# A change to a kernel

A Trainium2 kernel in raw Bass. Each change is traced through the code before it is run; then its result is given, and at the end why.

## The inputs

From the reference program:

~~~python
kernel_name = 'mk_decoder_preln_d2_seqx_r8_51af06'
~~~

The reference program's inputs, by name, type and shape:

~~~text
x: float32 [32, 128, 128]
ctx_1024: float32 [32, 128, 128]
itok_S_0_31: int32 [128]
L0_attn_W_DQ: float32 [64, 8]
L0_attn_W_UQ: float32 [8, 64]
L0_attn_W_DKV: float32 [128, 8]
L0_attn_W_UKV: float32 [16, 128]
L0_attn_W_QR: float32 [64, 8]
L0_attn_W_KR: float32 [64, 8]
L0_attn_W_O: float32 [8, 8]
L0_attn_q_norm_w: float32 [8]
L0_attn_k_norm_w: float32 [8]
L0_xattn_Wq: float32 [128, 128]
L0_xattn_Wkv: float32 [128, 16]
L0_xattn_Wc: float32 [128, 128]
L0_ffn_wf: float32 [128, 128]
L0_ffn_uf: float32 [128, 128]
L0_ffn_bf: float32 [128]
L0_ffn_wi: float32 [128, 128]
L0_ffn_ui: float32 [128, 128]
L0_ffn_bi: float32 [128]
L0_ffn_wc: float32 [128, 128]
L0_ffn_uc: float32 [128, 128]
L0_ffn_bc: float32 [128]
L0_ffn_wo: float32 [128, 128]
L0_ffn_uo: float32 [128, 128]
L0_ffn_bo: float32 [128]
L0_ffn_in_c: float32 [128]
L1_attn_Wq: float32 [128, 128]
L1_attn_bq: float32 [128]
L1_attn_Wk: float32 [128, 128]
L1_attn_bk: float32 [128]
L1_attn_Wv: float32 [128, 128]
L1_attn_bv: float32 [128]
L1_attn_Wp: float32 [128, 128]
L1_attn_bp: float32 [128]
L1_attn_Wo: float32 [128, 128]
L1_attn_bo: float32 [128]
L1_attn_u: float32 [1, 16, 1, 8]
L1_attn_v: float32 [1, 16, 1, 8]
L1_ffn_w_gate: float32 [16, 128]
L1_ffn_w1_e: float32 [16, 64, 128]
L1_ffn_w3_e: float32 [16, 64, 128]
L1_ffn_w2_e: float32 [16, 128, 64]
L1_ffn_w1_s: float32 [128, 128]
L1_ffn_w3_s: float32 [128, 128]
L1_ffn_w2_s: float32 [128, 128]
~~~

## The kernel

This version passes the check below. Parts that the changes do not touch are left out, as marked.

~~~python
from contextlib import ExitStack
import concourse.bass as bass
from concourse import mybir
F32 = mybir.dt.float32
BF16 = mybir.dt.bfloat16
I32 = mybir.dt.int32
ALU = mybir.AluOpType
ACT = mybir.ActivationFunctionType
AX = mybir.AxisListType
NB, S, D = 32, 128, 128
H, HD = 16, 8
R, PT = 4, 4
GW = 32
# ... lines 14 to 17 left out
STACK, USED = 64, 48
LEFT_SLOTS = ((0, 3, 1), (3, 2, 1), (5, 1, 1))
# ... lines 20 to 25 stand in the diff
EX, FW = 16, 64
TILES = EX * FW // 128 + 1
class Phase:
    pass
def wait(eng, sem, count):
    if isinstance(count, int) and count <= 0:
        return
    eng.wait_ge(sem, count)
def at(i, n=1):
    return bass.ds(i, n)
MANY = 99
def body_pairs(eng, body, tail=1):
    body(0, 0, NB - 1)
    body(1, 1, NB - 2)
    with eng.Fori(1, NB // 2 - tail) as pair:
        b = pair * 2
        body(b, 0, MANY)
# ... lines 43 to 48 stand in the diff
    body(1, 1, groups - 2)
    with eng.Fori(1, groups // 2 - 1) as pair:
        g = pair * 2
        body(g, 0, MANY)
        body(g + 1, 1, MANY)
    body(groups - 2, 0, 1)
    body(groups - 1, 1, 0)
def decoder(nc, t, out):
    with ExitStack() as ctx:
        def sb(name, shape, dt=F32):
            return ctx.enter_context(nc.sbuf_tensor(name, shape, dt))
        def sems(prefix, names):
            return [ctx.enter_context(nc.semaphore(f"{prefix}_{n}")) for n in names.split()]
        X = sb("X", [S, NB, D])
        consts = sb("consts", [128, C_END])
        ident = consts[:, C_ID:C_ID + 128]
        identb = sb("identb", [128, 128], BF16)
        causal4 = sb("causal4", [128, PT, 128], BF16)
        psum = ctx.enter_context(nc.psum_tensor("psum", [128, 8, 512], F32))
        bank = [psum[:, i, :] for i in range(8)]
# ... lines 69 to 76 left out
        xnT = sb("xnT", [D, S])
        squares = sb("squares", [S, 2 * H, HD])
# ... lines 79 to 84 stand in the diff
        kT = sb("kT", [128, 2, H // 2, S], BF16)
        values = sb("values", [S, 2, H, GW])
        outT = sb("outT", [128, R, S])
        negmax = sb("negmax", [S, 2, PT])
        probs = sb("probs", [S, 2, PT, S])
        probsT = sb("probsT", [S, 2, PT, S])
        recip = sb("recip", [S, H])
        attn = sb("attn", [S, 1, H, HD])
# ... lines 93 to 106 left out
        attnT = sb("attnT", [H * HD, S])
        stacks = sb("stacks", [S, 3, H, STACK], BF16)
        staged = sb("staged", [S, 3, H, HD])
        rest = sb("rest", [S, H, HD])
        v_stage = sb("v_stage", [S, 2, H, HD])
        KEYS = 192
        ctxT = sb("ctxT", [D, NB, S])
        w_qx = sb("w_qx", [D, D])
# ... lines 115 to 128 stand in the diff
        cell0 = sb("cell0", [D, 1])
        half_bias = sb("half_bias", [D, 2])
# ... lines 131 to 134 left out
        seqT = sb("seqT", [D, NB, S])
# ... lines 136 to 146 left out
        summed = sb("summed", [S, 2, PT, S])
# ... lines 148 to 152 left out
        xn4 = sb("xn4", [S, 4, D])
        itok = sb("itok", [1, S], I32)
# ... lines 155 to 160 stand in the diff
        w_down = sb("w_down", [128, TILES, D])
        spread = yT[0:3 * EX, 0:TILES - 1, :]
        spreadb = sb("spreadb", [3 * EX, TILES - 1, 128], BF16)
        xT = summed[:, :, :, :]
        scores4 = sb("scores4", [S, 4, EX])
        top = sb("top", [S, 4, 4, 2, 2])
# ... lines 167 to 188 left out
        k0 = Phase()
# ... lines 190 to 192 left out
        [A.proj, A.sq, A.ms, A.mse, A.rr, A.qn, A.qtop, A.kn1, A.kn2, A.kn, A.ktop, A.split, A.vst, A.v,
         A.qT_ps, A.qT, A.kT_ps, A.kT, A.s, A.mx, A.p, A.pT_ps, A.pT, A.o, A.oT, A.oT_ps, A.rec, A.on, A.x] = sems(
            "a", "proj sq ms mse rr qn qtop kn1 kn2 kn ktop split vst v qT_ps qT kT_ps kT s mx p pT_ps pT o "
            "oT oT_ps rec on x")
        norm = sems("norm", "stats aggr var rstd xn xnT_ps xnT")
        def share_norm(q, base):
            q.base = base
            q.stats, q.aggr, q.var, q.rstd, q.xn, q.xnT_ps, q.xnT = norm
        share_norm(A, 0)
        A.summed, A.mixed, A.out_free, A.attn_free = A.s, A.p, A.on, A.x
        A.scores, A.prob_bank, A.out_bank = quads[0:2], bank[2:4], bank[4]
# ... lines 204 to 218 stand in the diff
        share_norm(C, 2 * NB)
        C.ln_bank = bank[2]
        STEP_GROUPS = NB // 4
        C.gate_bank = bank[0:2]
        C.h_bank, C.hT_bank = bank[4:6], bank[6:8]
        P = Phase()
        [P.proj, P.q2, P.q, P.k, P.split, P.vst, P.v, P.bias, P.q2T_ps, P.q2T, P.qT_ps, P.qT, P.kT_ps, P.kT,
         P.e, P.es, P.s, P.add, P.mx, P.p, P.pT_ps, P.pT, P.o, P.oT, P.oT_ps, P.rec, P.on, P.aT_ps, P.aT,
         P.y, P.x, P.bqs, P.zeroed, P.pos, P.skewed, P.placed] = sems(
# ... lines 228 to 230 left out
        def operand_slots(which):
            return RIGHT_SLOTS if which == K else LEFT_SLOTS
        def splits(n, which=0):
            return SPLIT_STEPS * (3 * n + which + 1)
        P.summed, P.mixed, P.out_free, P.attn_free = P.add, P.p, P.x, P.aT_ps
        P.score_bank = quads[0:2]
# ... lines 237 to 242 stand in the diff
        share_norm(E, 3 * NB + NB // 4)
        E.ln_bank = bank[5]
        E.y_bank, E.turn_bank = bank[0:2], bank[2:4]
# ... lines 246 to 292 left out
        F.combine_bank, F.y_bank, F.ln_bank, F.gate_bank = bank[4], bank[5], bank[6], bank[7]
# ... lines 294 to 300 left out
        def ln_stats(dve, q, b, prev):
# ... lines 302 to 312 left out
        def turn_xn(pe, q, n, free, free_count):
            wait(pe, q.xn, q.base + n + 1)
            wait(pe, free, free_count)
            pe.transpose(q.ln_bank[:, 0:S], xn[:, 0, :], ident).then_inc(q.xnT_ps, 1)
        def save_xnT(act, q, n, dst, free, free_count):
            wait(act, q.xnT_ps, q.base + n + 1)
            wait(act, free, free_count)
            act.activation(dst, q.ln_bank[:, 0:S], ACT.Copy).then_inc(q.xnT, 1)
        def split_heads(pool, which, slots, sem, count, begin):
            src, stack = staged[:, which, :, :], stacks[:, which, :, :].rearrange("s h (t d) -> s h t d", d=HD)
            def part(i):
                first, n, step = slots[i]
# ... lines 325 to 337 left out
        def part_slots(which, slots, i):
            first, n, step = slots[i]
            return stacks[:, which, :, :].rearrange("s h (t d) -> s h t d", d=HD)[:, :, first:first + (n - 1) * step + 1:step, :]
        def first_part(act, which, slots, src, sem):
            n = slots[0][1]
            act.activation(part_slots(which, slots, 0), src.unsqueeze(2).broadcast_to([S, H, n, HD]), ACT.Copy).then_inc(sem, 1)
        def other_parts(dve, which, slots, sem, count):
            wait(dve, sem, count)
            dve.tensor_tensor(rest[:, :, :], staged[:, which, :, :], part_slots(which, slots, 0)[:, :, 0, :], ALU.subtract).then_inc(sem, 1)
            wait(dve, sem, count + 1)
            n = slots[1][1]
            dve.tensor_copy(part_slots(which, slots, 1), rest[:, :, :].unsqueeze(2).broadcast_to([S, H, n, HD])).then_inc(sem, 1)
            wait(dve, sem, count + 2)
            dve.tensor_tensor(part_slots(which, slots, 2)[:, :, 0, :], rest[:, :, :], part_slots(which, slots, 1)[:, :, 0, :],
                              ALU.subtract).then_inc(sem, 1)
        def turn_stack(pe, q, which, sem):
            turned = q.head_bank.bitcast(BF16).rearrange("k (t s) -> k t s", s=S)
            for t in range(H // 2):
                last = pe.transpose(turned[:, t, :], stacks[:, which, 2 * t:2 * t + 2, :].rearrange("s h k -> s (h k)"), identb[:, :])
            last.then_inc(sem, 1)
        def save_stack(act, q, ps, sem, dst, n, free=None, free_count=0):
            wait(act, ps, n + 1)
            if free is not None:
                wait(act, free, free_count)
# ... lines 362 to 384 stand in the diff
            wait(pool, q.xn, q.base + n)
            pool.tensor_tensor(out=rstd[:, :], in0=vareps[:, :], in1=minus_half[:, 0:1], op=ALU.pow).then_inc(q.rstd, 1)
        def ln_apply(dve, q, b, n):
            wait(dve, q.rstd, q.base + n + 1)
            wait(dve, q.xnT_ps, q.base + n)
            dve.tensor_scalar(xn[:, :, :], X[:, at(b), :], meanvar[:, 0:1], rstd[:, 0:1],
                              ALU.subtract, ALU.mult).then_inc(q.xn, 1)
        def row_max(dve, q, n, r):
            wait(dve, q.summed, n * R + r + 1)
            wait(dve, q.p, n * R + r - 1)
            scores = q.scores[r % 2]
# ... lines 396 to 400 left out
        def exps(act, q, n, r):
            wait(act, q.mx, n * R + r + 1)
            wait(act, q.pT_ps, n * R + r - 1)
            for p in range(PT):
                last = act.activation(probs[:, r % 2, p, :], q.scores[r % 2][:, p, :], ACT.Exp,
                                      bias=negmax[:, r % 2, p:p + 1], scale=1.0)
            last.then_inc(q.p, 1)
        def turn_probs(pe, q, n, r):
            wait(pe, q.mixed, n * R + r + 1)
            wait(pe, q.pT, n * R + r - 1)
            for p in range(PT):
                last = pe.transpose(q.prob_bank[r % 2][:, p * S:(p + 1) * S], q.probs[:, r % 2, p, :], ident)
            last.then_inc(q.pT_ps, 1)
        def save_probsT(dve, q, n, r):
            wait(dve, q.pT_ps, n * R + r + 1)
            wait(dve, q.o, n * R + r - 1)
            dve.tensor_copy(probsT[:, r % 2, :, :].rearrange("s p k -> s (p k)"), q.prob_bank[r % 2]).then_inc(q.pT, 1)
        def weigh_values(pe, q, n, par, r):
# ... lines 419 to 427 left out
        def save_outT(act, q, n):
            wait(act, q.o, (n + 1) * R)
            wait(act, q.oT_ps, n)
            act.activation(outT[:, :, :].rearrange("k r s -> k (r s)"), q.out_bank, ACT.Copy).then_inc(q.oT, 1)
# ... lines 432 to 436 left out
        def normalise(dve, q, n, denominators=None):
            turned = q.out_bank.rearrange("s (h k) -> s h k", h=H)
# ... lines 439 to 461 left out
        def _(sp):
# ... lines 463 to 518 left out
            for g in range(NG):
                sp.wait_ge(F.x, g + 1)
                sp.dma_start(out[4 * g:4 * g + 4].rearrange("b s d -> s b d"), X[:, 4 * g:4 * g + 4, :]).then_inc(done.out, 16)
            sp.wait_ge(done.out, 16 * NG)
        @block.gpsimd
        def _(pool):
            pool.dma_start(X[:, :, :], t["x"].rearrange("b s d -> s b d")).then_inc(ld.x, 16)
            pool.memset(stacks[:, :, :, :], 0.0).then_inc(k0.zero, 1)
            pool.memset(values[:, :, :, :], 0.0).then_inc(k0.ones, 1)
            pool.wait_ge(k0.ones, 1)
# ... lines 529 to 535 stand in the diff
                wait(pool, A.mse, n + 1)
# ... lines 537 to 540 left out
            def residual(n):
                wait(pool, A.on, n + 1)
                pool.tensor_tensor(out=X[:, at(n), :], in0=X[:, at(n), :],
                                   in1=attn[:, :, :, :].rearrange("s a h d -> s a (h d)"), op=ALU.add).then_inc(A.x, 1)
            def place_v(n, par):
                wait(pool, A.vst, n + 1)
                wait(pool, A.o, (n - 1) * R)
                pool.sem_inc(k0.carry, 1)
# ... lines 549 to 559 left out
            for n in range(3):
                ln_rstd(pool, A, n)
# ... lines 562 to 564 left out
                    place_v(0, 0)
# ... lines 566 to 594 stand in the diff
                ln_group_rstd(pool, C, 0)
                with pool.Fori(1, STEP_GROUPS) as g:
                    ln_group_rstd(pool, C, g)
            recurrence()
            def relative_attention():
                def place_v(n, par):
                    wait(pool, P.vst, n + 1)
                    wait(pool, P.o, (n - 1) * R)
                    pool.tensor_tensor(out=values[:, par, :, 0:HD], in0=v_stage[:, par, :, :],
                                       in1=bias_rows[:, 4, :].rearrange("s (h d) -> s h d", h=H), op=ALU.add).then_inc(P.v, 1)
# ... lines 605 to 608 left out
                def split(n, which):
# ... lines 610 to 671 left out
        def _(dve):
# ... lines 673 to 705 left out
            def query_parts(n):
                wait(dve, A.qtop, n + 1)
                other_parts(dve, QUERY, LEFT_SLOTS, A.split, 6 * n)
# ... lines 709 to 766 left out
            row_max(dve, A, 0, 0)
# ... lines 768 to 828 stand in the diff
                def cell(s):
                    wait(dve, C.f, s + 1)
                    dve.scalar_tensor_tensor(out=keep[:, :], in0=gates[:, 0, :], scalar=1.0, in1=cell2[:, :],
                                             op0=ALU.add, op1=ALU.mult).then_inc(C.keep, 1)
                    wait(dve, C.c, s + 1)
                    dve.scalar_tensor_tensor(out=fresh[:, :], in0=gates[:, 1, :], scalar=1.0, in1=gates[:, 2, :],
                                             op0=ALU.add, op1=ALU.mult).then_inc(C.fresh, 1)
                    wait(dve, C.fresh, s + 1)
                    dve.scalar_tensor_tensor(out=cell2[:, :], in0=keep[:, :], scalar=0.5, in1=fresh[:, :],
                                             op0=ALU.mult, op1=ALU.add).then_inc(C.cell, 1)
                dve.wait_ge(ld.g, LOADS_C)
                dve.tensor_scalar(uc[:, :, :], uc[:, :, :], 0.5, None, ALU.mult).then_inc(C.scaled, 1)
                dve.tensor_scalar(half_bias[:, :], gate_bias[:, 0:2], 0.5, None, ALU.mult).then_inc(C.scaled, 1)
# ... lines 842 to 874 left out
            def relative_attention():
                proj = P.ln_bank[:, 128:512].rearrange("s (w h d) -> s w h d", w=3, h=H)
                def rows(i):
# ... lines 878 to 1088 left out
        def _(act):
# ... lines 1090 to 1128 left out
            for n in range(3):
# ... lines 1130 to 1134 left out
                if n == 0:
                    top_key(0)
                    save_stack(act, A, A.qT_ps, A.qT, qT[:, 0, :, :], 0)
                    save_stack(act, A, A.kT_ps, A.kT, kT[:, 0, :, :], 0)
            exps(act, A, 0, 0)
# ... lines 1140 to 1202 stand in the diff
            def recurrence():
                def activate(s, par):
                    wait(act, C.g, s + 1)
                    bank_g = C.gate_bank[par].rearrange("m (g s) -> m g s", g=4)
                    act.activation(gates[:, 0, :], bank_g[:, 0, :], ACT.Tanh, bias=half_bias[:, 0:1], scale=0.5).then_inc(C.f, 1)
                    act.activation(gates[:, 1, :], bank_g[:, 1, :], ACT.Tanh, bias=half_bias[:, 1:2], scale=0.5)
                    act.activation(gates[:, 2, :], bank_g[:, 2, :], ACT.Tanh, bias=gate_bias[:, 2:3], scale=1.0).then_inc(C.c, 1)
                act.wait_ge(B.x, NB)
                act.wait_ge(C.scaled, 2)
                def save_group(g):
                    wait(act, C.xnT_ps, C.base + g + 1)
                    act.activation(seqT[:, at(4 * g, 4), :], C.ln_bank.rearrange("d (b s) -> d b s", b=4), ACT.Copy).then_inc(C.xnT, 1)
                def body(g, left):
                    for k in range(4):
                        activate(4 * g + k, k % 2)
                        if left >= 2 and k == 2:
                            save_group(g + 2)
# ... lines 1220 to 1225 left out
                def squash(g, par):
                    wait(act, C.z, g + 1)
                    wait(act, C.hT_ps, g - 1)
                    act.activation(hidden[:, par, :, :].rearrange("o b s -> o (b s)"), C.h_bank[par], ACT.Tanh,
                                   bias=gate_bias[:, 3:4], scale=1.0).then_inc(C.h, 1)
# ... lines 1231 to 1364 left out
        def _(pe):
# ... lines 1366 to 1376 left out
            def project(n):
                wait(pe, A.xnT, n + 1)
                wait(pe, A.kn, n)
                wait(pe, A.vst, n)
                pe.matmul(A.proj_bank, xnT[:, :], wblk[:, :, :, :].rearrange("e w h d -> e (w h d)"),
                          start=True, stop=True).then_inc(A.proj, 1)
            def score(n, par, r):
# ... lines 1384 to 1388 left out
                for p in range(PT):
                    last = pe.matmul(bank[r % 2][:, p * S:(p + 1) * S], rows_of(qT[:, par, :, :], r, p),
                                     rows_of(kT[:, par, :, :], r, p), start=False, stop=(p == PT - 1),
                                     skip_group_check=True)
                last.then_inc(A.s, 1)
            def turn_queries(n):
                wait(pe, A.split, 6 * n + 3)
                wait(pe, A.kT, n)
                turn_stack(pe, A, QUERY, A.qT_ps)
# ... lines 1398 to 1428 left out
            for n in range(3):
# ... lines 1430 to 1432 left out
                if n == 0:
                    turn_queries(0)
                    turn_keys(0)
            score(0, 0, 0)
            score(0, 0, 1)
            body_pairs(pe, body, tail=2)
            turn_out(pe, A, NB - 1)
# ... lines 1440 to 1506 stand in the diff
            cross_attention()
            def recurrence():
                def inputs(s, par):
                    wait(pe, C.c, s - 1)
                    for g in range(3):
                        pe.matmul(C.gate_bank[par][:, g * S:(g + 1) * S].unsqueeze(1), wx[:, g, :], seqT[:, at(s), :],
# ... lines 1513 to 1564 left out
            def relative_attention():
                def project(n):
                    wait(pe, P.xnT, P.base + n + 1)
                    pe.matmul(P.ln_bank[:, 128:512], xnT[:, :], wqkv[:, :, :].rearrange("e w d -> e (w d)"),
                              start=True, stop=True).then_inc(P.proj, 1)
# ... lines 1570 to 1585 left out
                def score(n, par, r):
                    if r == 0:
                        wait(pe, P.kT, n + 1)
                    wait(pe, P.add, n * R + r - 1)
                    for p in range(PT):
                        last = pe.matmul(P.score_bank[r % 2][:, p, :], rows_of(qT[:, par, :, :], r, p),
                                         rows_of(kT[:, par, :, :], r, p), start=True, stop=True)
                    last.then_inc(P.s, 1)
                def body(b, par, left):
                    later = not isinstance(b, int) or b > 0
# ... lines 1596 to 1799 left out
~~~

## The check

Each version is built for the chip and then run in the instruction-level simulator with its race detector on. The run must end, and the outputs must be finite and agree with the reference within bounds. A version can fail by a data race, a semaphore race, a deadlock, NaN or inf, wrong values, a read of memory that it has not written, or a refusal by the build. The simulator fills memory that was never written with NaN and refuses most reads of bytes that still belong to an earlier tile.

## Change 1, to the kernel above

~~~diff
--- before.py
+++ after.py
@@ -20,6 +20,7 @@
 RIGHT_SLOTS = ((1, 3, 2), (2, 2, 2), (0, 1, 1))
 SPLIT_STEPS = 4
 QUERY, KEY = 1, 2
+MAX_SLOT = 56
 C_ID, C_CAUSAL, C_HEAD, C_REP, C_SIN = 0, 128, 256, 272, 400
 C_TIE_G, C_TIE_E, C_PARTS = 528, 544, 800
 C_END = 802
@@ -43,6 +44,14 @@
         body(b + 1, 1, MANY)
     for b in range(NB - 2 * tail, NB):
         body(b, b % 2, NB - 1 - b)
+def body_quads(eng, body):
+    for b in range(4):
+        body(b, b, NB - 1 - b)
+    with eng.Fori(1, NB // 4 - 1) as quad:
+        for k in range(4):
+            body(quad * 4 + k, k, MANY)
+    for b in range(NB - 4, NB):
+        body(b, b % 4, NB - 1 - b)
 def group_pairs(eng, body):
     groups = NB // 4
     body(0, 0, groups - 1)
@@ -79,6 +88,7 @@
         ms = sb("ms", [S, 2 * H])
         ms_eps = sb("ms_eps", [S, 2 * H])
         rr = sb("rr", [S, 2 * H])
+        rowmax = sb("rowmax", [S, 2, H])
         kn1 = sb("kn1", [S, H, HD])
         kn2 = sb("kn2", [S, H, HD])
         qT = sb("qT", [128, 2, H // 2, S], BF16)
@@ -115,14 +125,13 @@
         w_kv = sb("w_kv", [D, 2 * HD])
         w_kvx = sb("w_kvx", [D, 2, STACK // HD, HD])
         w_cx = sb("w_cx", [D, D])
-        k3T = sb("k3T", [128, 2, KEYS])
+        BOTH = 128
+        one_rows = sb("one_rows", [128, 1])
+        k3T = sb("k3T", [128, 2, 2 * BOTH])
         key_top = sb("key_top", [128, KEYS], BF16)
         key_rest = sb("key_rest", [128, KEYS])
-        kstack = sb("kstack", [128, 2, KEYS], BF16)
-        kvT = sb("kvT", [128, S])
-        v8 = sb("v8", [S, 2, GW])
-        probs3 = sb("probs3", [S, 2, PT, KEYS])
-        denom = sb("denom", [S, 2, H])
+        kstack = sb("kstack", [128, 4, KEYS], BF16)
+        v8 = sb("v8", [S, 4, 3, GW])
         wx = sb("wx", [D, 4, D])
         uc = sb("uc", [D, 4, D])
         gate_bias = sb("gate_bias", [D, 4])
@@ -155,6 +164,7 @@
         gathered = pos_score[:, :, :, :]
         yT = sb("yT", [D, NB, S])
         y_stage = hidden[:, :, :, :]
+        shiftedT = seqT[:, 16:24, :].rearrange("k a s -> k (a s)").bitcast(BF16).rearrange("k (a t s) -> k a t s", a=2, t=H // 2)
         w_gate = sb("w_gate", [D, EX])
         w_up1 = sb("w_up1", [D, TILES, 128])
         w_up3 = sb("w_up3", [D, TILES, 128])
@@ -204,15 +214,17 @@
         A.ln_bank, A.proj_bank, A.head_bank = bank[5], bank[6], bank[7]
         A.probs, A.shared_v, A.stacked = probs, None, True
         B = Phase()
-        [B.proj, B.q, B.k, B.kv, B.ksum, B.split, B.ks, B.vT_ps, B.v, B.qT_ps, B.qT, B.s, B.mx, B.p, B.ab,
-         B.pT_ps, B.pT, B.o, B.oT, B.oT_ps, B.rec, B.on, B.aT_ps, B.aT, B.y, B.x] = sems(
-            "b", "proj q k kv ksum split ks vT_ps v qT_ps qT s mx p ab pT_ps pT o oT oT_ps rec on aT_ps aT y "
+        [B.proj, B.q, B.kv, B.split, B.ks, B.vT_ps, B.v, B.qT_ps, B.qT, B.s, B.mx, B.nm, B.again_ps, B.again,
+         B.s2, B.s2b, B.p, B.pb, B.o, B.oT, B.oT_ps, B.rec, B.on, B.aT_ps, B.aT, B.y, B.x] = sems(
+            "b", "proj q kv split ks vT_ps v qT_ps qT s mx nm again_ps again s2 s2b p pb o oT oT_ps rec on aT_ps aT y "
             "x")
         share_norm(B, NB)
-        B.summed, B.mixed, B.out_free, B.attn_free = B.s, B.ab, B.x, B.aT_ps
-        B.scores = [psum[:, 2 * i:2 * i + 2, 0:2 * KEYS].rearrange("s b (h k) -> s b h k", h=2) for i in range(2)]
-        B.prob_bank, B.out_bank, B.ln_bank, B.head_bank = bank[4:6], bank[6], bank[7], bank[7]
-        B.probs, B.shared_v, B.stacked = probs, v8, True
+        B.attn_free = B.aT_ps
+        B.max_space = psum[:, 0:2, 0:2 * KEYS].rearrange("s b (h k) -> s b h k", h=2)
+        B.score_bank, B.sum_bank, B.out_bank, B.ln_bank, B.head_bank = bank[2:4], bank[4], bank[5], bank[6], bank[7]
+        B.attn_space, B.y_space = B.head_bank[:, 0:S], B.head_bank[:, S:S + D]
+        B.stacked = True
+        probs_sum = probs
         C = Phase()
         [C.g, C.f, C.c, C.keep, C.fresh, C.cell, C.zero_cell, C.scaled, C.z, C.h, C.hT_ps, C.x] = sems(
             "c", "g f c keep fresh cell zero_cell scaled z h hT_ps x")
@@ -237,6 +249,7 @@
         P.scores = [summed[:, i, :, :] for i in range(2)]
         P.prob_bank, P.out_bank, P.ln_bank, P.pos_bank, P.head_bank = bank[2:4], bank[4], bank[5], bank[6], bank[7]
         P.probs, P.shared_v, P.stacked = probs, None, True
+        P.attn_space, P.y_space = P.out_bank[:, 144:144 + S], P.out_bank[:, 272:272 + D]
         E = Phase()
         [E.by_pool, E.by_dve, E.by_act, E.mm, E.ev, E.st, E.turned, E.x] = sems(
             "e", "by_pool by_dve by_act mm ev st turned x")
@@ -362,23 +375,24 @@
             act.activation(dst.rearrange("k t s -> k (t s)"), q.head_bank.bitcast(BF16), ACT.Copy).then_inc(sem, 1)
         def head(r, p):
             return 8 * (r // 2) + 2 * p + r % 2
-        def rows_of(turned, r, p):
+        def rows_of(turned, r, p, used=USED):
             half = (r % 2) * STACK
-            return turned[half:half + USED, head(r, p) // 2, :]
+            return turned[half:half + used, head(r, p) // 2, :]
         def turn_attn(pe, q, n):
             wait(pe, q.on, n + 1)
             wait(pe, q.aT, n)
-            pe.transpose(q.out_bank[:, 144:144 + S], attn[:, 0, :, :].rearrange("s h d -> s (h d)"), ident).then_inc(q.aT_ps, 1)
+            pe.transpose(q.attn_space, attn[:, 0, :, :].rearrange("s h d -> s (h d)"), ident).then_inc(q.aT_ps, 1)
         def save_attnT(act, q, n):
             wait(act, q.aT_ps, n + 1)
             wait(act, q.y, n)
-            act.activation(attnT[:, :], q.out_bank[:, 144:144 + S], ACT.Copy).then_inc(q.aT, 1)
+            act.activation(attnT[:, :], q.attn_space, ACT.Copy).then_inc(q.aT, 1)
         def output(pe, q, n, weights):
             wait(pe, q.aT, n + 1)
-            pe.matmul(q.out_bank[:, 272:272 + D], attnT[:, :], weights, start=True, stop=True).then_inc(q.y, 1)
+            wait(pe, q.x, n)
+            pe.matmul(q.y_space, attnT[:, :], weights, start=True, stop=True).then_inc(q.y, 1)
         def residual_y(dve, q, n):
             wait(dve, q.y, n + 1)
-            dve.tensor_tensor(X[:, at(n), :], X[:, at(n), :], q.out_bank[:, 272:272 + D].unsqueeze(1), ALU.add)\
+            dve.tensor_tensor(X[:, at(n), :], X[:, at(n), :], q.y_space.unsqueeze(1), ALU.add)\
                .then_inc(q.x, 1)
         def ln_rstd(pool, q, n):
             wait(pool, q.var, q.base + n + 1)
@@ -529,7 +543,13 @@
             pool.memset(values[:, :, :, HD:HD + 1], 1.0).then_inc(k0.ones, 1)
             pool.memset(minus_half[:, :], -0.5).then_inc(k0.half, 1)
             pool.memset(w_kvx[:, :, :, :], 0.0).then_inc(k0.kvzero, 1)
-            pool.memset(v8[:, :, :], 0.0).then_inc(k0.kvzero, 1)
+            pool.memset(v8[:, :, :, :], 0.0).then_inc(k0.kvzero, 1)
+            pool.wait_ge(k0.kvzero, 2)
+            pool.memset(v8[:, :, 0, HD:HD + 1], 1.0).then_inc(k0.kvzero, 1)
+            for half in range(2):
+                pool.wait_ge(k0.kvzero, 3 + half)
+                pool.memset(v8[half * STACK:(half + 1) * STACK, :, 1 + half, HD:HD + 1], 1.0).then_inc(k0.kvzero, 1)
+            pool.wait_ge(k0.kvzero, 5)
             pool.memset(pos_rows[:, :, :, 0:1], 0.0).then_inc(P.zeroed, 1)
             pool.wait_ge(k0.half, 1)
             def rms_rsqrt(n):
@@ -566,29 +586,45 @@
             body_pairs(pool, body, tail=2)
             residual(NB - 1)
             def cross_attention():
-                def key_sum(n, par):
-                    wait(pool, B.k, 2 * (n + 1))
-                    pool.tensor_tensor(out=k3T[:, par, 64:128], in0=k3T[:, par, 0:64], in1=k3T[:, par, 128:192],
-                                       op=ALU.add).then_inc(B.ksum, 1)
-                def mix(n, r):
-                    wait(pool, B.p, n * R + r + 1)
-                    wait(pool, B.pT_ps, n * R + r - 1)
-                    pool.tensor_tensor(out=probs[:, r % 2, :, :], in0=probs3[:, r % 2, :, 0:128],
-                                       in1=probs3[:, r % 2, :, 64:192], op=ALU.add).then_inc(B.ab, 1)
-                def body(b, par, left):
-                    mix(b, 0)
-                    if left >= 1:
-                        key_sum(b + 1, 1 - par)
-                    mix(b, 1)
-                    mix(b, 2)
-                    if left >= 2:
-                        ln_rstd(pool, B, b + 2)
-                    mix(b, 3)
+                def key_top_1(n, par):
+                    wait(pool, B.kv, n + 1)
+                    wait(pool, B.ks, 4 * n)
+                    pool.sem_inc(k0.carry, 1)
+                    pool.tensor_copy(key_top[:, :], k3T[:, par, 0:KEYS]).then_inc(B.ks, 1)
+                def key_top_2(n):
+                    wait(pool, B.ks, 4 * n + 2)
+                    pool.sem_inc(k0.carry, 1)
+                    pool.tensor_copy(key_top[:, :], key_rest[:, :]).then_inc(B.ks, 1)
+                def query_parts(n, par):
+                    wait(pool, B.q, 2 * n + 2)
+                    pool.sem_inc(k0.carry, 1)
+                    pool.tensor_tensor(out=rest[:, :, :], in0=staged[:, par, :, :], in1=part_slots(par, LEFT_SLOTS, 0)[:, :, 0, :],
+                                       op=ALU.subtract).then_inc(B.split, 1)
+                    wait(pool, B.split, 3 * n + 1)
+                    pool.sem_inc(k0.carry, 1)
+                    twice = LEFT_SLOTS[1][1]
+                    pool.tensor_copy(part_slots(par, LEFT_SLOTS, 1), rest[:, :, :].unsqueeze(2).broadcast_to([S, H, twice, HD]))\
+                        .then_inc(B.split, 1)
+                    wait(pool, B.split, 3 * n + 2)
+                    pool.tensor_tensor(out=part_slots(par, LEFT_SLOTS, 2)[:, :, 0, :], in0=rest[:, :, :],
+                                       in1=part_slots(par, LEFT_SLOTS, 1)[:, :, 0, :], op=ALU.subtract).then_inc(B.split, 1)
+                def body(b, four, left):
+                    par = four % 2
+                    if left >= 2:
+                        query_parts(b + 2, par)
+                        key_top_1(b + 2, par)
+                    if left >= 3:
+                        ln_rstd(pool, B, b + 3)
+                    if left >= 2:
+                        key_top_2(b + 2)
                 pool.wait_ge(A.x, NB)
-                ln_rstd(pool, B, 0)
-                key_sum(0, 0)
-                ln_rstd(pool, B, 1)
-                body_pairs(pool, body)
+                for n in range(2):
+                    ln_rstd(pool, B, n)
+                    query_parts(n, n)
+                    key_top_1(n, n)
+                    key_top_2(n)
+                ln_rstd(pool, B, 2)
+                body_quads(pool, body)
             cross_attention()
             def recurrence():
                 pool.wait_ge(B.x, NB)
@@ -768,61 +804,76 @@
             body_pairs(dve, body, tail=2)
             normalise(dve, A, NB - 1)
             def cross_attention():
-                def key_stack(n, par):
-                    keys = k3T[:, par, :]
-                    wait(dve, B.ksum, n + 1)
-                    wait(dve, B.ks, 4 * n)
-                    dve.tensor_copy(key_top[:, :], keys).then_inc(B.ks, 1)
+                def key_rest_of(n, par):
                     wait(dve, B.ks, 4 * n + 1)
-                    dve.scalar_tensor_tensor(out=key_rest[:, :], in0=key_top[:, :], scalar=consts[:, C_PARTS:C_PARTS + 1], in1=keys,
-                                             op0=ALU.mult, op1=ALU.add).then_inc(B.ks, 1)
-                    wait(dve, B.ks, 4 * n + 2)
-                    dve.tensor_copy(key_top[:, :], key_rest[:, :]).then_inc(B.ks, 1)
+                    dve.scalar_tensor_tensor(out=key_rest[:, :], in0=key_top[:, :], scalar=consts[:, C_PARTS:C_PARTS + 1],
+                                             in1=k3T[:, par, 0:KEYS], op0=ALU.mult, op1=ALU.add).then_inc(B.ks, 1)
+                def key_stack(n, four):
                     wait(dve, B.ks, 4 * n + 3)
-                    wait(dve, B.s, (n - 1) * R)
-                    dve.scalar_tensor_tensor(out=kstack[:, par, :], in0=key_top[:, :], scalar=consts[:, C_PARTS + 1:C_PARTS + 2],
+                    wait(dve, B.s2, (n - 3) * R)
+                    wait(dve, B.s2b, (n - 3) * 2)
+                    dve.scalar_tensor_tensor(out=kstack[:, four, :], in0=key_top[:, :], scalar=consts[:, C_PARTS + 1:C_PARTS + 2],
                                              in1=key_rest[:, :], op0=ALU.mult, op1=ALU.add).then_inc(B.ks, 1)
-                def query_parts(n):
-                    wait(dve, B.q, 2 * n + 2)
-                    other_parts(dve, QUERY, LEFT_SLOTS, B.split, 3 * n)
-                def body(b, par, left):
-                    row_max(dve, B, b, 1)
-                    save_probsT(dve, B, b, 0)
-                    row_max(dve, B, b, 2)
-                    if not isinstance(b, int) or b > 0:
-                        normalise(dve, B, b - 1, denom[:, 1 - par, :].unsqueeze(2))
+                def largest(n, par, r):
+                    wait(dve, B.s, n * R + r + 1)
+                    if r == 0:
+                        wait(dve, B.nm, 2 * (n - 1))
+                    first = head(r, 0)
+                    dve.tensor_reduce(rowmax[:, par, first:first + 2 * PT - 1:2].rearrange("s (b h) -> s b h", b=2), B.max_space,
+                                      AX.X, ALU.max, negate=True).then_inc(B.mx, 1)
+                def place_max(n, par):
+                    top, low = stacks[:, par, :, MAX_SLOT:MAX_SLOT + 1], stacks[:, par, :, MAX_SLOT + 1:MAX_SLOT + 2]
+                    wait(dve, B.mx, (n + 1) * R)
+                    wait(dve, B.qT_ps, n + 1)
+                    dve.tensor_copy(top, rowmax[:, par, :].unsqueeze(2)).then_inc(B.nm, 1)
+                    wait(dve, B.nm, 2 * n + 1)
+                    dve.tensor_tensor(low, rowmax[:, par, :].unsqueeze(2), top, ALU.subtract).then_inc(B.nm, 1)
+                def body(b, four, left):
+                    par = four % 2
+                    later = not isinstance(b, int) or b > 0
                     if left >= 1:
-                        query_parts(b + 1)
-                    if left >= 2:
-                        ln_stats(dve, B, b + 2, b + 2)
-                    save_probsT(dve, B, b, 1)
-                    row_max(dve, B, b, 3)
-                    if not isinstance(b, int) or b > 0:
+                        largest(b + 1, 1 - par, 1)
+                    if later:
+                        normalise(dve, B, b - 1)
+                    if left >= 3:
+                        ln_stats(dve, B, b + 3, b + 3)
+                    if left >= 1:
+                        largest(b + 1, 1 - par, 2)
+                    if later:
                         residual_y(dve, B, b - 1)
+                    if left >= 2:
+                        key_rest_of(b + 2, par)
                     if left >= 1:
-                        key_stack(b + 1, 1 - par)
-                    if left >= 2:
-                        ln_apply(dve, B, b + 2, b + 2)
-                    save_probsT(dve, B, b, 2)
-                    if left >= 1:
-                        row_max(dve, B, b + 1, 0)
-                    save_probsT(dve, B, b, 3)
+                        largest(b + 1, 1 - par, 3)
+                        place_max(b + 1, 1 - par)
+                    if left >= 2:
+                        key_stack(b + 2, (four + 2) % 4)
+                    if left >= 3:
+                        ln_apply(dve, B, b + 3, b + 3)
+                    if left >= 2:
+                        largest(b + 2, par, 0)
                 dve.wait_ge(ld.b, LOADS_B)
                 dve.tensor_scalar(w_qx[:, :], w_qx[:, :], SCALE, None, ALU.mult).then_inc(k0.wqx, 1)
                 dve.wait_ge(k0.kvzero, 1)
                 for slots, cols in [(slice(0, USED // HD), w_kv[:, 0:HD]), (slice(USED // HD, USED // HD + 1), w_kv[:, HD:2 * HD])]:
                     n = slots.stop - slots.start
                     dve.tensor_copy(w_kvx[:, :, slots, :], cols.unsqueeze(1).unsqueeze(1).broadcast_to([D, 2, n, HD])).then_inc(k0.wqx, 1)
+                dve.tensor_reduce(one_rows[:, :], ident.rearrange("s (a t) -> s a t", a=2)[:, :, MAX_SLOT:MAX_SLOT + 2], AX.XY, ALU.add)\
+                   .then_inc(k0.wqx, 1)
                 dve.wait_ge(A.x, NB)
-                ln_stats(dve, B, 0, 0)
-                ln_apply(dve, B, 0, 0)
-                query_parts(0)
-                key_stack(0, 0)
-                ln_stats(dve, B, 1, 1)
-                ln_apply(dve, B, 1, 1)
-                row_max(dve, B, 0, 0)
-                body_pairs(dve, body)
-                normalise(dve, B, NB - 1, denom[:, 1, :].unsqueeze(2))
+                for n in range(2):
+                    ln_stats(dve, B, n, n)
+                    ln_apply(dve, B, n, n)
+                    key_rest_of(n, n)
+                    key_stack(n, n)
+                ln_stats(dve, B, 2, 2)
+                ln_apply(dve, B, 2, 2)
+                for r in range(R):
+                    largest(0, 0, r)
+                place_max(0, 0)
+                largest(1, 1, 0)
+                body_quads(dve, body)
+                normalise(dve, B, NB - 1)
                 residual_y(dve, B, NB - 1)
             cross_attention()
             def recurrence():
@@ -1140,63 +1191,78 @@
             body_pairs(act, body, tail=2)
             save_outT(act, A, NB - 1)
             def cross_attention():
-                def save_q(n):
+                def save_q(n, par):
                     wait(act, B.proj, n + 1)
-                    wait(act, B.split, 3 * n)
+                    wait(act, B.split, 3 * (n - 1))
                     queries = B.ln_bank[:, 128:256].rearrange("s (h d) -> s h d", h=H)
-                    act.activation(staged[:, QUERY, :, :], queries, ACT.Copy).then_inc(B.q, 1)
-                    wait(act, B.qT_ps, n)
-                    first_part(act, QUERY, LEFT_SLOTS, queries, B.q)
+                    act.activation(staged[:, par, :, :], queries, ACT.Copy).then_inc(B.q, 1)
+                    wait(act, B.again_ps, n - 1)
+                    first_part(act, par, LEFT_SLOTS, queries, B.q)
                 def save_kv(n, par):
+                    wait(act, B.proj, n + 1)
                     wait(act, B.ks, 4 * (n - 1))
-                    for c in range(2):
-                        act.activation(k3T[:, par, 128 * c:128 * c + 64], B.ln_bank[:, 256 + 64 * c:320 + 64 * c], ACT.Copy).then_inc(B.k, 1)
-                    wait(act, B.vT_ps, n)
-                    act.activation(kvT[:, :], B.ln_bank[:, 256:384], ACT.Copy).then_inc(B.kv, 1)
-                def save_v(n, par):
+                    wait(act, B.vT_ps, n - 1)
+                    act.activation(k3T[:, par, :], B.ln_bank[:, 256:512], ACT.Identity, bias=one_rows[:, 0:1], scale=1.0).then_inc(B.kv, 1)
+                def save_v(n, four):
                     wait(act, B.vT_ps, n + 1)
-                    wait(act, B.o, (n - 1) * R)
-                    act.activation(v8[:, par, 0:HD], B.ln_bank[:, 384 + USED:384 + USED + HD], ACT.Copy).then_inc(B.v, 1)
-                def exps3(n, par, r):
-                    wait(act, B.mx, n * R + r + 1)
-                    wait(act, B.ab, n * R + r - 1)
-                    wait(act, B.on, n - 1)
-                    for p in range(PT):
-                        h = r * PT + p
-                        last = act.activation(probs3[:, r % 2, p, :], B.scores[r % 2][:, p // 2, p % 2, :], ACT.Exp,
-                                              bias=negmax[:, r % 2, p:p + 1], scale=1.0, accum_out=denom[:, par, h:h + 1])
-                    last.then_inc(B.p, 1)
-                def body(b, par, left):
-                    exps3(b, par, 1)
+                    wait(act, B.o, (n - 3) * R)
+                    act.activation(v8[:, four, 0, 0:HD], B.ln_bank[:, USED:USED + HD], ACT.Copy)
+                    for half in range(2):
+                        rows = slice(half * STACK, (half + 1) * STACK)
+                        last = act.activation(v8[rows, four, 1 + half, 0:HD], B.ln_bank[rows, BOTH + USED:BOTH + USED + HD], ACT.Copy)
+                    last.then_inc(B.v, 1)
+                def save_queries(n, par):
+                    save_stack(act, B, B.qT_ps, B.qT, qT[:, par, :, :], n, B.s, (n - 1) * R)
+                def save_again(n, par):
+                    wait(act, B.again_ps, n + 1)
+                    wait(act, B.s2, (n - 1) * R)
+                    wait(act, B.s2b, (n - 1) * 2)
+                    act.activation(shiftedT[:, par, :, :].rearrange("k t s -> k (t s)"), B.head_bank.bitcast(BF16), ACT.Copy)\
+                       .then_inc(B.again, 1)
+                def exps_turned(n, r):
+                    wait(act, B.s2, n * R + r + 1)
+                    wait(act, B.o, n * R + r - 1)
+                    act.activation(probsT[:, r % 2, :, :].rearrange("k p s -> k (p s)"), B.score_bank[r % 2], ACT.Exp).then_inc(B.p, 1)
+                def exps_sum(n, j):
+                    wait(act, B.s2b, 2 * n + j + 1)
+                    wait(act, B.o, n * R + 2 * j - 2)
+                    act.activation(probs_sum[:, j, :, :].rearrange("k p s -> k (p s)"), B.sum_bank, ACT.Exp).then_inc(B.pb, 1)
+                def body(b, four, left):
+                    par = four % 2
+                    later = not isinstance(b, int) or b > 0
+                    if later:
+                        save_outT(act, B, b - 1)
+                    exps_turned(b, 0)
+                    exps_turned(b, 1)
+                    exps_sum(b, 0)
+                    if left >= 2:
+                        save_q(b + 2, par)
+                        save_kv(b + 2, par)
+                    if later:
+                        save_attnT(act, B, b - 1)
+                    if left >= 2:
+                        save_v(b + 2, (four + 2) % 4)
+                    exps_turned(b, 2)
+                    exps_turned(b, 3)
+                    exps_sum(b, 1)
+                    if left >= 2:
+                        save_queries(b + 2, par)
                     if left >= 1:
-                        save_v(b + 1, 1 - par)
-                    if not isinstance(b, int) or b > 0:
-                        save_outT(act, B, b - 1)
-                    exps3(b, par, 2)
-                    if not isinstance(b, int) or b > 0:
-                        save_attnT(act, B, b - 1)
-                    if left >= 1:
-                        save_stack(act, B, B.qT_ps, B.qT, qT[:, 1 - par, :, :], b + 1)
-                    exps3(b, par, 3)
-                    if left >= 2:
-                        save_xnT(act, B, b + 2, xnT[:, :], B.proj, b + 2)
-                    if left >= 1:
-                        exps3(b + 1, 1 - par, 0)
-                    if left >= 2:
-                        save_q(b + 2)
-                        save_kv(b + 2, par)
+                        save_again(b + 1, 1 - par)
+                    if left >= 3:
+                        save_xnT(act, B, b + 3, xnT[:, :], B.proj, b + 3)
                 act.wait_ge(A.x, NB)
-                act.wait_ge(k0.kvzero, 2)
-                save_xnT(act, B, 0, xnT[:, :], B.proj, 0)
-                save_q(0)
-                save_kv(0, 0)
-                save_v(0, 0)
-                save_stack(act, B, B.qT_ps, B.qT, qT[:, 0, :, :], 0)
-                save_xnT(act, B, 1, xnT[:, :], B.proj, 1)
-                save_q(1)
-                save_kv(1, 1)
-                exps3(0, 0, 0)
-                body_pairs(act, body)
+                act.wait_ge(k0.kvzero, 5)
+                act.wait_ge(k0.wqx, 4)
+                for n in range(2):
+                    save_xnT(act, B, n, xnT[:, :], B.proj, n)
+                    save_q(n, n)
+                    save_kv(n, n)
+                    save_v(n, n)
+                    save_queries(n, n)
+                save_xnT(act, B, 2, xnT[:, :], B.proj, 2)
+                save_again(0, 0)
+                body_quads(act, body)
                 save_outT(act, B, NB - 1)
                 save_attnT(act, B, NB - 1)
             cross_attention()
@@ -1440,67 +1506,121 @@
             def cross_attention():
                 def project(n):
                     wait(pe, B.xnT, B.base + n + 1)
+                    wait(pe, B.v, n)
                     pe.matmul(B.ln_bank[:, 128:256], xnT[:, :], w_qx[:, :], start=True, stop=True)
-                    pe.matmul(B.ln_bank[:, 256:384].unsqueeze(1), w_kvx[:, :, :, :].rearrange("e a t d -> e (a t d)"), ctxT[:, at(n), :],
-                              start=True, stop=True).then_inc(B.proj, 1)
+                    both = w_kvx[:, :, :, :].rearrange("e a t d -> e (a t d)")
+                    pe.matmul(B.ln_bank[:, 256:384].unsqueeze(1), both, ctxT[:, at(n), :], start=True, stop=True)
+                    sums = B.ln_bank[:, 384:512].rearrange("s (c k) -> s c k", c=2)
+                    for c in range(2):
+                        last = pe.matmul(sums, both, ctxT[:, at(n), c * 64:(c + 1) * 64].broadcast_to([D, 2, 64]),
+                                         start=(c == 0), stop=(c == 1))
+                    last.then_inc(B.proj, 1)
                 def turn_v(n, par):
                     wait(pe, B.kv, n + 1)
-                    pe.transpose(B.ln_bank[:, 384:512],
-                                 kvT[:, :], ident).then_inc(B.vT_ps, 1)
-                def turn_queries(n):
-                    wait(pe, B.v, n + 1)
+                    wait(pe, B.q, 2 * n + 2)
+                    for w in range(2):
+                        last = pe.transpose(B.ln_bank[:, w * 128:(w + 1) * 128], k3T[:, par, w * 128:(w + 1) * 128], ident)
+                    last.then_inc(B.vT_ps, 1)
+                def turn_queries(n, par):
                     wait(pe, B.split, 3 * n + 3)
-                    turn_stack(pe, B, QUERY, B.qT_ps)
-                def score(n, par, r):
+                    wait(pe, B.qT, n)
+                    wait(pe, B.again, n - 1)
+                    wait(pe, B.x, n - 2)
+                    turn_stack(pe, B, par, B.qT_ps)
+                def turn_again(n, par, turned_before):
+                    wait(pe, B.nm, 2 * n + 2)
+                    wait(pe, B.qT, turned_before)
+                    turn_stack(pe, B, par, B.again_ps)
+                def score(n, par, four, r):
                     if r == 0:
                         wait(pe, B.qT, n + 1)
                         wait(pe, B.ks, 4 * (n + 1))
+                    wait(pe, B.mx, n * R + r)
+                    for p in range(PT):
+                        last = pe.matmul(B.max_space[:, p // 2, p % 2, :], rows_of(qT[:, par, :, :], r, p),
+                                         kstack[(r % 2) * STACK:(r % 2) * STACK + USED, four, :], start=True, stop=True)
+                    last.then_inc(B.s, 1)
+                def moving(par, r):
+                    half, first = (r % 2) * STACK, head(r, 0) // 2
+                    return shiftedT[half:half + STACK, par, first:first + PT, :].rearrange("k t s -> k (t s)")
+                def score_turned(n, par, four, r):
+                    if r == 0:
+                        wait(pe, B.again, n + 1)
                     wait(pe, B.p, n * R + r - 1)
+                    half = (r % 2) * STACK
+                    pe.matmul(B.score_bank[r % 2], kstack[half:half + STACK, four, 0:BOTH], moving(par, r),
+                              start=True, stop=True).then_inc(B.s2, 1)
+                def score_sums(n, par, four, j):
+                    wait(pe, B.pb, 2 * n + j)
+                    pe.sem_inc(k0.carry, 1)
+                    for half in range(2):
+                        rows = slice(half * STACK, (half + 1) * STACK)
+                        last = pe.matmul(B.sum_bank[rows, :], kstack[rows, four, BOTH:KEYS], moving(par, 2 * j + half),
+                                         start=True, stop=True)
+                    last.then_inc(B.s2b, 1)
+                def weigh(n, four, r):
+                    wait(pe, B.p, n * R + r + 1)
+                    if r == 0:
+                        wait(pe, B.v, n + 1)
+                        wait(pe, B.on, n)
                     for p in range(PT):
-                        last = pe.matmul(B.scores[r % 2][:, p // 2, p % 2, :], rows_of(qT[:, par, :, :], r, p),
-                                         kstack[(r % 2) * STACK:(r % 2) * STACK + USED, par, :], start=True, stop=True)
-                    last.then_inc(B.s, 1)
-                def body(b, par, left):
+                        pe.matmul(B.out_bank[p * GW:(p + 1) * GW, r * S:(r + 1) * S], v8[:, four, 0, :], probsT[:, r % 2, p, :],
+                                  start=True, stop=False, skip_group_check=True)
+                    wait(pe, B.pb, 2 * n + r // 2 + 1)
+                    for p in range(PT):
+                        last = pe.matmul(B.out_bank[p * GW:(p + 1) * GW, r * S:(r + 1) * S], v8[:, four, 1 + r % 2, :],
+                                         probs_sum[:, r // 2, p, :], start=False, stop=True, skip_group_check=True)
+                    last.then_inc(B.o, 1)
+                def body(b, four, left):
+                    par, next_four, after_four = four % 2, (four + 1) % 4, (four + 2) % 4
                     later = not isinstance(b, int) or b > 0
-                    score(b, par, 2)
-                    turn_probs(pe, B, b, 0)
+                    score_turned(b, par, four, 0)
+                    score_turned(b, par, four, 1)
+                    score_sums(b, par, four, 0)
                     if left >= 1:
-                        turn_v(b + 1, 1 - par)
+                        score(b + 1, 1 - par, next_four, 1)
+                    if left >= 2:
+                        project(b + 2)
                     if later:
                         turn_out(pe, B, b - 1)
-                    score(b, par, 3)
-                    turn_probs(pe, B, b, 1)
+                    weigh(b, four, 0)
+                    weigh(b, four, 1)
+                    if left >= 1:
+                        score(b + 1, 1 - par, next_four, 2)
                     if later:
                         turn_attn(pe, B, b - 1)
-                    if left >= 1:
-                        turn_queries(b + 1)
+                    if left >= 2:
+                        turn_v(b + 2, par)
                     if later:
                         output(pe, B, b - 1, w_cx[:, :])
-                    turn_probs(pe, B, b, 2)
+                    score_turned(b, par, four, 2)
+                    score_turned(b, par, four, 3)
                     if left >= 1:
-                        score(b + 1, 1 - par, 0)
-                    weigh_values(pe, B, b, par, 0)
-                    weigh_values(pe, B, b, par, 1)
-                    if left >= 2:
-                        turn_xn(pe, B, b + 2, B.qT, b + 2)
-                    turn_probs(pe, B, b, 3)
+                        score(b + 1, 1 - par, next_four, 3)
+                    score_sums(b, par, four, 1)
+                    if left >= 2:
+                        turn_queries(b + 2, par)
+                    weigh(b, four, 2)
                     if left >= 1:
-                        score(b + 1, 1 - par, 1)
-                    weigh_values(pe, B, b, par, 2)
-                    if left >= 2:
-                        project(b + 2)
-                    weigh_values(pe, B, b, par, 3)
+                        turn_again(b + 1, 1 - par, b + 3 if left >= 2 else NB)
+                    if left >= 2:
+                        score(b + 2, par, after_four, 0)
+                    weigh(b, four, 3)
+                    if left >= 3:
+                        turn_xn(pe, B, b + 3, B.v, b + 3)
                 pe.wait_ge(A.x, NB)
                 pe.wait_ge(k0.wqx, 3)
-                turn_xn(pe, B, 0, B.qT, 0)
-                project(0)
-                turn_v(0, 0)
-                turn_queries(0)
-                turn_xn(pe, B, 1, B.qT, 1)
-                project(1)
-                score(0, 0, 0)
-                score(0, 0, 1)
-                body_pairs(pe, body)
+                for n in range(2):
+                    turn_xn(pe, B, n, B.v, n)
+                    project(n)
+                    turn_v(n, n)
+                    turn_queries(n, n)
+                turn_xn(pe, B, 2, B.v, 2)
+                for r in range(R):
+                    score(0, 0, 0, r)
+                turn_again(0, 0, 2)
+                score(1, 1, 1, 0)
+                body_quads(pe, body)
                 turn_out(pe, B, NB - 1)
                 turn_attn(pe, B, NB - 1)
                 output(pe, B, NB - 1, w_cx[:, :])
~~~

### Trace

1. The diff, in order.
- `MAX_SLOT = 56`; `body_quads` (4 peeled trips, `Fori(1, 7)`, 4 peeled).
- Buffers: `rowmax`, `one_rows`, `k3T` [128,2,256], `kstack` and `v8` four deep; `kvT`, `probs3`, `denom` removed; `shiftedT` is a view of `seqT[:, 16:24]`.
- B semaphores renamed. Banks: max 0-1, scores 2-3, sums 4, out 5, ln 6, head 7, with `attn_space`/`y_space` inside bank 7.
- `rows_of` gains `used`; `output` gains `wait(pe, q.x, n)`; P gets the old spaces.
- Pool: `v8` memsets; query split and `key_top` copies. DVE: `largest`, `place_max`, `key_rest_of`, `key_stack`. ACT: `exps_turned`, `exps_sum`, `save_again`. PE: all of B.

2. Names and shapes. The B target list and the string both hold 27 names. SBUF growth is about 512 + 768 + 1280 + 128 bytes plus `one_rows`; over 6.5 KB is removed, so space falls. `shiftedT`: 8·128 fp32 = 2048 bf16 = 2·8·128. `B.out_free`, `B.scores`, `B.prob_bank` vanish; the printed helpers that read them (`row_max`, `exps`, `turn_probs`, `save_probsT`) are not called for B. `turn_out` and `normalise` are partly left out; what is printed shows no read of a missing name.

3. Are the extra contraction rows right? `w_kvx` fills slots 0-5 with keys and 6 with values; slot 7 is zero, so projected rows 56-63 are zero. `one_rows` sums `ident` columns 56, 57, 120, 121, giving 1 in those rows, and `save_kv` adds it as the bias. Query columns 56-57 receive the negated maximum in two bf16 parts. Rows 48-55 hold values in `kstack`, but query columns 48-55 keep the zero of the `stacks` memset. Rows 56-57 of `kstack` depend on `C_PARTS` there, whose fill is not printed; a zero coefficient gives exactly 1.

4. Is the arithmetic the old one? The old mix gave keys i and i+64 the summed key's probability, with a denominator over 192. Now `v8[...,0]` weighs 128 keys with a ones column. `v8[...,1+half]` has only rows of its half nonzero, with ones there. `probs_sum[:, r//2]` carries r=2j in rows 0-63 and r=2j+1 in rows 64-127, matching `1 + r % 2`. The denominator again covers 128 + 64. `rowmax` for r=3 takes heads 9, 11, 13, 15, as `rows_of` does.

5. PSUM flags. In `project`, the sums pair starts at c=0 and accumulates at c=1 with nothing between. In `weigh`, each p is its own 32-partition quadrant; `start=True` clears that quadrant's bits in bank 5, and the `start=False` matmul for the same columns comes before the next r. The Trainium skill's PSUM page says that only bits are cleared, so finished columns for earlier r survive.

6. Do row tiles collide? `score_turned` uses half 0 with bank 2 and half 1 with bank 3. `score_sums` puts two row tiles in bank 4, on partitions 0-63 and 64-127. The PSUM page measures collisions per bank × quadrant; these quadrants differ. Scores of different halves in banks 0-1 are separated by `wait(pe, B.mx, n * R + r)`.

7. Bank 7 is the crowded one. Middle trip b=10: `score_turned(10,0)` waits `B.again` 11, so the turned copy is saved; `turn_attn(9)` then writes. `output(9)` waits `aT` 10. `turn_queries(12)` waits `B.x` 10, the residual of 9, plus `qT` 12 and `again` 11. `turn_again(11)` waits `qT` 13. At b=30 there is no `turn_queries`: does `turn_again(31)` overwrite y(29) early? It waits `nm` 64, incremented by `place_max(31)`, which follows `residual_y(29)` on DVE, a strict FIFO, and itself waits on later `mx` increments. At the end `turn_attn(31)` waits `on` 32, after `residual_y(30)`. Covered.

8. Bank 6. `turn_v` overwrites columns 0-255; it waits `kv` n+1 and `q` 2n+2, so both query reads are over. `turn_xn(b+3)` waits `v` b+3, `project` waits `xnT` and `v` n. Each PE write follows ACT's last read.

9. Single and paired buffers. `rest` on Pool has no own wait at the start of `query_parts(n)`. Is the previous third operation ordered? `B.q` 2n+2 comes from `save_q(n)`, which on ACT follows `save_queries(n-1)`, which needs `qT_ps` n, which needs `split` 3n. Ordered. `stacks[:, par]`: `first_part` waits `again_ps` n-1, the second turn of n-2. `kstack[four]` waits `s2` (n-3)·4 and `s2b` (n-3)·2, all of n-4. `v8[four]` waits `o` (n-3)·4. `key_top` and `key_rest` alternate through `ks` 4n to 4n+4. `probs_sum[j]` waits `o` 4n+2j-2, exactly the last reader.

10. Deadlock. Preamble: PE turns, projects, `turn_v`, `turn_queries` per n; ACT, Pool and DVE follow the same order; `turn_again(0,0,2)` needs `qT` 2 from n=1 and `nm` 2 from `place_max(0)`. Trip 0: `turn_queries(2)` has `x` 0 and `again` 1; `save_queries(2)` precedes `save_again(1)` on ACT, as on PE. Middle: `score(b+2,0)` needs `key_stack(b+2)`, which needs Pool's `key_top_2` after `ln_rstd(b+3)`, whose `ln_stats` is earlier on DVE. DVE `residual_y(b-1)` needs `output`, behind `turn_v`, which needs `save_kv`, ahead of `save_attnT` on ACT. No cycle. Last: b=28 handles 31 for the norm, b=29 for projection; the counts end at NB. P's added wait needs only the preceding residual.

11. First writes and hand-over. `kvzero` climbs 2, 3, 4, 5 and ACT waits 5; `wqx` reaches 4 and ACT waits 4 before using `one_rows`. `shiftedT[:, par]` is written whole by each `save_again` before reading; the recurrence refills `seqT` only after `B.x` NB. `k0.carry` is raised by two engines in the printed lines, but no printed line waits on it. In P, polluted columns 56-57 lie outside `rows_of`'s 48 rows.

12. Forecast: nothing fails in the printed lines. The riskiest new access is `turn_queries` over the y region of bank 7, closed by `wait(pe, B.x, n - 2)`. The residue is the unseen `C_PARTS` rows and the unseen parts of shared helpers. A pass is expected.

Verdict before the run: it passes the check (chance of passing: 77 in 100).

### Result

The version passed the check. It also gave the right result on a Trainium2 chip.

## Why change 1 passed

A near version failed with a data race:

~~~text
PsumBankConflict: PSUM bank conflict (core 0): DVE READ(psum) and the earlier PE WRITE(psum) both use PSUM bank 0, partitions 0-31, and nothing orders them: the earlier instruction is PE instruction #2549 and engine DVE is only synchronized with PE instructions through #2548.
Prior Instruction I-9471 :  PE Matmult wait:S[b_on]>=1 out=[dt.float32@psum_set+384:[[4096, 128], [1, 128]]] in=[dt.float32@consts_set:[[802, 128], [1, 128]], dt.float32@attn_set:[[128, 128], [1, 128]]] start_tensor_calc=True stop_tensor_calc=True is_transpose=True tile_size=(128, 128) tile_position=(0, 0)  update:S[b_aT_ps]++1
[cut]
~~~

From that version to this one:

~~~diff
--- before.py
+++ after.py
@@ -222,6 +222,6 @@
         B.attn_free = B.aT_ps
         B.max_space = psum[:, 0:2, 0:2 * KEYS].rearrange("s b (h k) -> s b h k", h=2)
-        B.attn_space, B.y_space = bank[0][:, 2 * KEYS:2 * KEYS + S], bank[1][:, 2 * KEYS:2 * KEYS + D]
         B.score_bank, B.sum_bank, B.out_bank, B.ln_bank, B.head_bank = bank[2:4], bank[4], bank[5], bank[6], bank[7]
+        B.attn_space, B.y_space = B.head_bank[:, 0:S], B.head_bank[:, S:S + D]
         B.stacked = True
         probs_sum = probs
@@ -1526,4 +1526,5 @@
                     wait(pe, B.qT, n)
                     wait(pe, B.again, n - 1)
+                    wait(pe, B.x, n - 2)
                     turn_stack(pe, B, par, B.qT_ps)
                 def turn_again(n, par, turned_before):
~~~

The sharpest risk is where the attention transpose and output product land. `B.max_space` takes banks 0 and 1, which DVE's `largest` reads after waiting, of PE's semaphores, only on `B.s`. In the PE body `turn_attn(pe, B, b - 1)` follows `score(b + 1, 1 - par, next_four, 2)`, so it can write while DVE reduces those scores.

The near version put `B.attn_space` in spare columns of bank 0. Its message blames a PE transpose of `attn_set` at `psum+384`, waiting `S[b_on]>=1`, with DVE synchronized only through the PE instruction before it. That is `turn_attn` for n = 0; the DVE read is likely `largest(2, 0, 2)`. The columns differ, but the rule, in the message and on the Trainium skill's PSUM page, goes by bank and quadrant.

Here both spaces sit in `B.head_bank`, bank 7, which `largest` never reads. `score_turned`'s wait on `B.again` n + 1 frees that bank before `turn_attn`. DVE's `residual_y` reads it, so the next PE write must wait: `wait(pe, B.x, n - 2)` in `turn_queries` asks, for n = b + 2, for x = b, which includes the residual of b - 1. At b = 30, with no `turn_queries`, `turn_again(31)` waits `nm` 64, raised after `residual_y(29)` in DVE order. The bank-7 placement without that wait was not run.

The trace in hindsight. The forecast was right. Step 7 decided it: it followed bank 7 through a middle trip and the tail and named the `B.x` wait. Step 6 named, for the row tiles, the `B.mx` wait, which also orders `score`'s writes in banks 0-1 after DVE's reduction.

Step 3 rested on the unprinted `C_PARTS` rows ("a zero coefficient gives exactly 1"), and step 2 on helpers partly left out. The passing result agrees with both and settles the doubt step 12 kept about them, as far as the check's values go. Step 11's doubt about `k0.carry` raised by two engines in the printed lines also ended without a semaphore race being reported.

To carry over. When a change moves PSUM scratch into another bank, list every engine that reads that bank, whatever its columns, and find the wait that orders each PE write against each such read, the peeled last trips included.
